# A change to a kernel

A Trainium2 kernel in raw Bass. Each change is traced through the code before it is run; then its result is given, and at the end why.

## The inputs

The reference program's inputs, by name, type and shape:

~~~text
x: float32 [625, 768]
src: int32 [10625]
dst: int32 [10625]
edge_type_3: int32 [10625]
edge_type_34: int32 [10625]
node_type_3: int32 [625]
L0_gnn_W_rel: float32 [34, 768, 768]
L0_gnn_W_root: float32 [768, 768]
L0_gnn_b_rgcn: float32 [768]
L0_gnn_W_gcn: float32 [768, 768]
L0_gnn_b_gcn: float32 [768]
L1_gnn_W1: float32 [768, 768]
L1_gnn_b1: float32 [768]
L1_gnn_W2: float32 [768, 768]
L1_gnn_b2: float32 [768]
L2_gnn_node_emb: float32 [3, 128]
L2_gnn_w_rel1: float32 [3, 896, 896]
L2_gnn_w_root1: float32 [896, 896]
L2_gnn_b1: float32 [896]
L2_gnn_w_rel2: float32 [3, 896, 768]
L2_gnn_w_root2: float32 [896, 768]
L2_gnn_b2: float32 [768]
L2_gnn_w_rel3: float32 [3, 768, 768]
L2_gnn_w_root3: float32 [768, 768]
L2_gnn_b3: float32 [768]
L3_gnn_W: float32 [768, 768]
L3_gnn_b: float32 [768]
~~~

## The kernel

This version passes the check below. Parts that the changes do not touch are left out, as marked.

~~~python
from collections import namedtuple
from contextlib import ExitStack
import concourse.bass as bass
from concourse import mybir
ALU = mybir.AluOpType
ACT = mybir.ActivationFunctionType
AX_X = mybir.AxisListType.X
F32 = mybir.dt.float32
F32R = mybir.dt.float32r
F16 = mybir.dt.float16
I32 = mybir.dt.int32
U16 = mybir.dt.uint16
N = 625
NT = 5
NP = N // NT
NPC = NP + 1
NC = NT * NPC
BANK = 512
PART = (NC // 4 * 2 + 2, NC - NC // 4 * 2 - 2)
LEFT = BANK - PART[0]
# ... lines 21 to 23 left out
EP = 125
EC = E // EP
SLOT = 128
LOT = 6
UNIT = 3
UNIT_COLS = UNIT * SLOT
# ... lines 30 to 49 left out
def row_statistics(v, stats, x, k):
    half = x.shape[2] // 2
# ... lines 52 to 54 left out
def row_scales(v, then, dve, inverted, rooted, count, moments, stats, var, rstd, tmp, tiles):
    at = slice(tiles[0], tiles[-1] + 1)
# ... lines 57 to 61 left out
    dve.wait_ge(rooted, count)
    newton_rsqrt(v, then, rstd[:, at], var[:, at], tmp[:, at])
def load_rows(nc, block, sem, source, h, parts, dinv, adj_all, a, ones_f, ones):
# ... lines 65 to 76 left out
    def _(sp):
        rows = source.rearrange("(k p) f -> p k f", p=NP)
        for f in range(fc):
            for part in (slice(0, 112), slice(112, NP)):
                sp.dma_start(chunk(h[part], f), chunk(rows[part], f)).then_inc(loaded[f], 16)
    @block.gpsimd
    def _(pool):
        nc.gpsimd.memset(ones_f[:], 1.0).then_inc(ones_ready, 1)
        pool.wait_ge(ones_ready, 1)
        nc.gpsimd.tensor_copy(ones[:], ones_f[:]).then_inc(ones_ready, 1)
# ... lines 87 to 95 left out
    def _(dve):
# ... lines 97 to 102 left out
        for f in range(fc):
# ... lines 104 to 106 left out
            v.tensor_tensor(chunk(h_lo, f), chunk(h, f), chunk(h_hi, f).bitcast(F32), ALU.subtract).then_inc(split, 1)
# ... lines 108 to 112 left out
def layer_buffers(nc, tag, ctx, width, out_width, mean, relations):
    fc = width // 128
    made = {}
    def sb(name, shape, dt):
        made[name] = ctx.enter_context(nc.sbuf_tensor(f"{tag}_{name}", shape, dt))
    if mean:
        sb("a_raw", [NP, NT, NC], U16)
        sb("ones", [NP, 2], F32R)
# ... lines 121 to 133 left out
    made["ps_g"] = ctx.enter_context(nc.psum_tensor(f"{tag}_ps_g", [128, 2, 2 * BANK], F32))
# ... lines 135 to 138 left out
def layer(nc, block, sem, buffers, index, before, tag, h, parts, a, width, out_width, bias, w_rel, relations,
# ... lines 140 to 143 left out
    half = out_width // 2
# ... lines 145 to 151 left out
    if mean:
        a_raw, ones, inv_rows = (buffers[name] for name in ("a_raw", "ones", "inv_rows"))
# ... lines 154 to 188 left out
    def _(sp):
# ... lines 190 to 203 left out
        if mean:
            with sp.Fori(0, relations) as r:
                sp.wait_ge(a_ready, r + 1)
                sp.dma_start(a_raw[:].rearrange("p k (a c) -> p (k a) c", a=2),
                             adj[bass.ds(r * NT, NT)].rearrange("k a p c -> p (k a) c")).then_inc(a_loaded, 16)
# ... lines 209 to 217 left out
    def _(act):
# ... lines 219 to 223 left out
        def chunk(s, f, to, source, uses, which, k):
            weights(s, f, uses)
            act.wait_ge(which, k)
            nc.scalar.copy(to, source).then_inc(g_hi_ready, 1)
# ... lines 228 to 265 left out
    def _(dve):
        v = nc.vector
        chain = [0]
        def then(ins):
            chain[0] += 1
            ins.then_inc(step, 1)
            dve.wait_ge(step, chain[0])
        def w_low(s, f):
            dve.wait_ge(w_hi_ready, s * fc + f + 1)
            v.tensor_tensor(w_lo[:, f, :], w_raw[:, f % ring, :], w_hi[:, f, :].bitcast(F32),
                            ALU.subtract).then_inc(w_ready, 1)
        def g_low(s, f, source, only=lambda cols: cols):
            dve.wait_ge(g_hi_ready, s * fc + f + 1)
            v.tensor_tensor(only(g_lo[:, f, :]), only(source), only(g_hi[:, f, :].bitcast(F32)),
                            ALU.subtract).then_inc(g_ready, 1)
        def take(s, first, last, relation=None):
            for d in range(NT):
                dve.wait_ge(o_summed, s * NT + d + 1)
                ps = ps_o[0:NP, d % 2, :, 0:half]
                to = (x if into_x else h)[:, d, 0:out_width].rearrange("p (a o) -> p a o", a=2)
# ... lines 286 to 290 left out
                v.scalar_tensor_tensor(to, ps, by, base, ALU.mult, ALU.add).then_inc(o_taken, 1)
# ... lines 292 to 294 left out
        def finish(d):
            rows = h[:, d, 0:out_width]
            if x is None:
                if relu:
# ... lines 299 to 301 left out
                    v.tensor_tensor(h_lo[:, d, 0:out_width], rows, h_hi[:, d, 0:out_width].bitcast(F32),
                                    ALU.subtract).then_inc(rows_split, 1)
# ... lines 304 to 331 left out
        def lower_parts(group):
            for d in group:
                dve.wait_ge(hi_ready, d + 1)
                v.scalar_tensor_tensor(h_lo[:, d, 0:out_width], h[:, d, 0:out_width], 0.0,
                                       h_hi[:, d, 0:out_width].bitcast(F32), ALU.max, ALU.subtract).then_inc(rows_split, 1)
# ... lines 337 to 376 left out
    def _(pe):
        t = nc.tensor
        def products(s):
            for d in range(NT):
# ... lines 381 to 384 left out
                for a_half in range(2):
                    cols = slice(a_half * half, (a_half + 1) * half)
                    for f in range(fc):
# ... lines 388 to 394 left out
                        mm = t.matmul(out, g_lo[:, f, rows], w_hi[:, f, cols], start=False, stop=(f == fc - 1))
                mm.then_inc(o_summed, 1)
        def wait_rows(k):
            pe.wait_ge(rows_split_before, k + 1)
        def over_edges(s):
            for f in range(fc):
# ... lines 401 to 407 left out
                for k in range(NT):
                    if not mean and f == 0 and index > 0:
                        wait_rows(k)
                    for part, rows in enumerate((h_hi, h_lo)):
                        for p in range(2):
                            at, cols = (LEFT, slice(0, PART[0])) if p == 0 else (BANK, slice(PART[0], NC))
                            mm = t.matmul(ps_g[:, buf, at:at + PART[p]], rows[:, k, f * 128:(f + 1) * 128],
                                          a[:, k, cols], start=(k == 0 and part == 0),
                                          stop=(k == NT - 1 and part == 1))
                mm.then_inc(g_summed, 1)
        if root:
            for f in range(fc):
                if f >= 2:
                    pe.wait_ge(g_ready, f - 1)
                for d in range(NT):
# ... lines 423 to 425 left out
                    mm = t.transpose(ps_g[:, f % 2, at:at + NP], h[:, d, f * 128:(f + 1) * 128], ident[0:NP, 0:NP])
                mm.then_inc(g_summed, 1)
            products(0)
        if mean:
            with pe.Fori(0, relations) as r:
                pe.wait_ge(a_ready, r + 2)
                if count_rows:
                    pe.wait_ge(g_ready, step_of(r) * fc)
                    for d in range(NT):
                        for k in range(NT):
                            mm = t.matmul(ps_g[0:NP, 1, 2 * d:2 * d + 2], a[:, k, column(d):column(d) + NP], ones[:],
                                          start=(k == 0), stop=(k == NT - 1))
                    mm.then_inc(rows_counted, 1)
# ... lines 439 to 451 left out
def prepare(nc, tag, types, units, src, dst, etype, x_dram, w_root, bias, w_first, x, h, ident, slot_dst, src_index,
            row_index, row_inv, plan, dinv, rows, sums, spare_rows, node_rows, list_rows, list_now,
# ... lines 454 to 456 left out
    half = width // 2
    tiles = UNIT * units
    chunk = 17
    group = tiles // 6
    per = BANK // EC
    rank_banks = -(-types // per)
    row_cols = 3 * UNIT
    per_row = BANK // row_cols
    part_units = units // 2
    lot_slots = UNIT * SLOT
    absent = 4 * SLOT - 1
# ... lines 468 to 470 left out
    with ExitStack() as ctx:
        def sb(name, shape, dt):
            return ctx.enter_context(nc.sbuf_tensor(f"{tag}_{name}", shape, dt))
        sem = semaphores(nc, tag, ctx)
        raw = sb("raw", [EP, 3, EC], I32)
        key = sb("key", [EP, EC], F16)
        loads = sb("loads", [EP, 2, EC], F16)
        loads_by = sb("loads_by", [EP, 2, EC, SLOT_RUN], F16)
# ... lines 479 to 485 stand in the diff
        ident16 = sb("ident16", [SLOT, SLOT], F16)
        zeros = sb("zeros", [1, 1], F32)
        node_col = sb("node_col", [NP, NT], F32)
        spare = sb("spare", [SLOT, UNIT], F32)
        empty_rows = sb("empty_rows", [SLOT, 128], F32)
        early = sb("early", [SLOT, 6 * types * EC], F16)
        is_key = early[0:EP, 0:types * EC].rearrange("p (k c) -> p k c", c=EC)
        offsets = early[0:EC, types * EC:2 * types * EC].rearrange("p (k c) -> p k c", c=EC)
        diagonal_keys = early[0:types, 2 * types * EC:3 * types * EC].rearrange("p (k c) -> p k c", c=EC)
        bases = early[0:types, 3 * types * EC:4 * types * EC].rearrange("p (k c) -> p k c", c=EC)
        key_iota = early[0:EP, 4 * types * EC:5 * types * EC].rearrange("p (k c) -> p k c", c=EC)
        earlier_keys = early[0:EC, 5 * types * EC:6 * types * EC].rearrange("p (k c) -> p k c", c=EC)
        place = early[0:EP, 4 * types * EC:6 * types * EC].bitcast(F32)
        late = 2 * SLOT * part_units
        is_rank = early[0:NP, 0:late].rearrange("p (b s u) -> p b s u", b=2, u=part_units)
        rank_iotas = early[0:NP, late:late + SLOT * part_units].rearrange("p (s u) -> p s u", u=part_units)
        node_iota = early[:, 6 * types * EC - SLOT * group:6 * types * EC].rearrange("p (s t) -> p s t", t=group)
# ... lines 503 to 517 left out
        tile_flat = sb("is_tile", [SLOT, 2 * tiles * chunk], F16)
        at_slot = slot_flat[0:EP].rearrange("p (b i c s) -> p b i c s", b=2, i=2, c=chunk)
        is_tile = tile_flat[0:EP].rearrange("p (b c t) -> p b c t", b=2, c=chunk)
        node_tile_i = sb("node_tile_i", [SLOT, tiles], I32)
        node_tile = sb("node_tile", [SLOT, tiles], F16)
# ... lines 523 to 529 stand in the diff
        rank_i = sb("rank_i", [NP, NT, units], I32)
        rank_lo = sb("rank_lo", [NP, NT, units], F16)
        rank_hi = sb("rank_hi", [NP, NT, units], F16)
        third_iota = sb("third_iota", [NP, NT, UNIT, units], F16)
        node_number = sb("node_number", [NP, NT, units], F16)
        in_third = is_slot[:].rearrange("p c s -> p (c s)")[0:NP, 0:NT * tiles]\
            .rearrange("p (k t u) -> p k t u", k=NT, t=UNIT)
        load = early[0:NP, 6 * types * EC - SLOT * group:6 * types * EC - SLOT * group + NT * 3 * tiles]\
# ... lines 538 to 557 left out
        bank = ctx.enter_context(nc.psum_tensor(f"{tag}_ps", [SLOT, 8, BANK], F32))
        sums_bank, small_bank = 6, 7
        ps_rank = bank[0:EP, 0:rank_banks, 0:per * EC]
        ps_tile = bank[0:EC, sums_bank, 0:2 * types].rearrange("p (k a) -> p k a", a=2)
        ps_total = bank[0:types, small_bank, 0:2]
        ps_end = bank[0:types, small_bank, 2:4]
        ps_lots = bank[0:2, small_bank, 4:6]
# ... lines 565 to 573 stand in the diff
        def ps_count_rows(k):
# ... lines 575 to 580 stand in the diff
        ends_loaded = sem("ends_loaded")
        x_loaded = [sem(f"x_loaded{k}") for k in range(NT)]
        root_loaded = sem("root_loaded")
        bias_stored = sem("bias_stored")
        root_added = sem("root_added")
# ... lines 586 to 616 left out
        present_ready = sem("present_ready")
        count_ready = sem("count_ready")
# ... lines 619 to 640 left out
        def halves():
            return slice(0, 112), slice(112, NP)
        block = ctx.enter_context(nc.Block())
        @block.sync
        def _(sp):
# ... lines 646 to 650 left out
            sp.dma_start(sums, bias.unsqueeze(0).broadcast_to([N, width])).then_inc(bias_stored, 16)
# ... lines 652 to 663 left out
        def _(pool):
            g = nc.gpsimd
            def count_up(to, pattern, base=0, channel=0):
                g.iota(to, pattern, base=base, channel_multiplier=channel,
                       allow_small_or_imprecise_dtypes=True).then_inc(consts_ready, 1)
            def keep(to, op, pattern, fill):
                g.affine_select(out=to, in_=to, compare_op=op, fill=fill, base=0, pattern=pattern, channel_multiplier=-1)\
                    .then_inc(consts_ready, 1)
            count_up(iota[:], [[1, tiles]])
            g.memset(ones[:], 1.0).then_inc(consts_ready, 1)
            g.memset(lower[:], 1.0).then_inc(consts_ready, 1)
            g.memset(earlier[:], 1.0).then_inc(consts_ready, 1)
# ... lines 676 to 682 stand in the diff
            g.memset(ident[:], 0.0).then_inc(consts_ready, 1)
            g.memset(empty_rows[:], 0.0).then_inc(consts_ready, 1)
            g.memset(zeros[:], 0.0).then_inc(consts_ready, 1)
            count_up(rank_iota[:], [[1, SLOT]], base=-absent)
# ... lines 687 to 690 left out
            keep(ident[:], ALU.not_equal, [[1, SLOT]], 1.0)
            pool.wait_ge(sources_ready, 1)
            pool.wait_ge(rows_stored, 32)
            for j in range(UNIT):
                g.indirect_dma_start(out=e_raw[:, j, :], out_offset=None, in_=rows,
                                     in_offset=bass.IndirectOffsetOnAxis(ap=src_index[:, j:j + 1], axis=0))\
                    .then_inc(first_gathered, 16)
            pool.wait_ge(bias_stored, 16)
            for d in range(NT - 1):
                pool.wait_ge(o_taken, 2 * d + 2)
                g.indirect_dma_start(out=sums, in_=h[:, d, 0:width], in_offset=None, compute_op=ALU.add,
                                     out_offset=bass.IndirectOffsetOnAxis(ap=node_rows[:, d:d + 1], axis=0))\
# ... lines 703 to 706 left out
        def _(act):
# ... lines 708 to 725 left out
            for f in range(fc):
                act.wait_ge(turned, f + 1)
                s.copy(root_g[:, f, 0:4 * NP], bank[:, 2 * (f % 2), 0:4 * NP])
                s.copy(root_g[:, f, 4 * NP:N], bank[:, 2 * (f % 2) + 1, 0:NP]).then_inc(root_g_ready, 1)
# ... lines 730 to 732 left out
            def take(n):
                act.wait_ge(o_summed, n + 1)
                s.copy(h[:, n // 2, n % 2 * half:(n % 2 + 1) * half], bank[0:NP, 4 + n % 2, 0:half]).then_inc(o_taken, 1)
# ... lines 736 to 750 left out
            s.copy(count_rows[:, 4 * NP:N], bank[0:units, 1, 0:NP]).then_inc(count_rows_ready, 1)
# ... lines 752 to 756 left out
        def _(dve):
            v = nc.vector
            chain = [0]
            def then(ins):
                chain[0] += 1
                ins.then_inc(step, 1)
                dve.wait_ge(step, chain[0])
# ... lines 764 to 790 left out
            v.tensor_scalar(bases, diagonal_keys, base[:, 0:1], float(lot_slots), ALU.mult, ALU.mult).then_inc(bases_ready, 1)
# ... lines 792 to 800 left out
            for b0, b1 in ((0, 3), (3, rank_banks - 1), (rank_banks - 1, rank_banks)):
                dve.wait_ge(ranked, b1)
                k0, k1 = b0 * per, min(types, b1 * per)
                cols = (k1 - k0) * EC // (b1 - b0)
# ... lines 805 to 842 left out
            then(v.tensor_scalar(type_row[:], ps_type, float(types - 1), None, ALU.min))
            then(v.tensor_scalar(type_col[:], ps_type_col[:, 0:1], float(types - 1), None, ALU.min))
# ... lines 845 to 852 left out
            then(v.scalar_tensor_tensor(node_of[:], node_tile_i[:], -float(NP), ps_dst, ALU.mult, ALU.add))
            then(v.tensor_copy(node_tile[:], node_tile_i[:]))
            v.tensor_scalar(slot_dst[:, 0:tiles], ps_dst, 0.5, None, ALU.max)
            for k in range(NT):
                ins = v.tensor_scalar(in_tile[:, k, :], node_tile[:], float(k), None, ALU.is_equal)
            then(ins)
            dve.wait_ge(node_iota_ready, 1)
            for n in range(tiles // group):
                if n >= 2:
                    dve.wait_ge(nodes_used, n - 1)
                v.tensor_tensor(is_node[:, n % 2], node_iota,
# ... lines 864 to 876 stand in the diff
            dve.wait_ge(rank_iota_ready, 3)
            def is_rank_of(i):
                k, at = i // 2, slice(i % 2 * part_units, (i % 2 + 1) * part_units)
                if i >= 2:
# ... lines 881 to 889 left out
            then(v.tensor_scalar(third[:], ps_distinct, float(TWO), None, ALU.is_gt))
# ... lines 891 to 894 left out
            then(v.tensor_reduce(deg[:], count[:], AX_X, ALU.add))
# ... lines 896 to 898 left out
            then(v.tensor_scalar(whole_i[:], ps_whole, 1.0 / SLOT, -whole, ALU.mult, ALU.add))
            then(v.scalar_tensor_tensor(whole_lo[:], whole_i[:], -float(SLOT), ps_whole, ALU.mult, ALU.add))
            then(v.tensor_scalar(whole_hi[:], whole_i[:], float(SLOT), None, ALU.mult))
# ... lines 902 to 909 left out
            def rows_of(b, i):
                count_here = min(units, (b + 1) * per_row) - b * per_row
                flat = bank[:, 2 + b, 0:count_here * row_cols].rearrange("p (u a t) -> p u a t", a=3, t=UNIT)
                return slice(b * per_row, b * per_row + count_here), flat[:, :, i, :]
# ... lines 914 to 942 left out
        def _(pe):
            t = nc.tensor
            def keys_of(b):
                return slice(b * per, min(types, (b + 1) * per))
            def ranks(b):
                return bank[0:EP, b, 0:(keys_of(b).stop - keys_of(b).start) * EC]
            def turn(f):
# ... lines 950 to 953 left out
                for d in range(NT):
                    mm = t.transpose(ps_turned(f, d), h[:, d, f * 128:(f + 1) * 128], ident[0:NP, 0:NP])
                mm.then_inc(turned, 1)
            done = [0]
            def root(count):
                for i in range(done[0], done[0] + count):
                    n, f = i // fc, i % fc
                    cols = slice(n % 2 * half, (n % 2 + 1) * half)
                    out = bank[0:NP, 4 + n % 2, 0:half]
# ... lines 963 to 967 left out
                    mm = t.matmul(out, root_g[:, f, n // 2 * NP:(n // 2 + 1) * NP], root_w[:, f, cols],
                                  start=(f == 0), stop=(f == fc - 1))
                    if f == fc - 1:
                        mm.then_inc(o_summed, 1)
                done[0] += count
            def slots(n):
                pe.wait_ge(chunk_ready, n + 1)
                for c in range(chunk):
                    for i in range(2):
                        mm = t.matmul(ps_slot[:, i, 0:tiles], at_slot[:, n % 2, i, c, :], is_tile[:, n % 2, c, :],
                                      start=(n == 0 and c == 0 and i == 0),
                                      stop=(n == EC // chunk - 1 and c == chunk - 1), skip_group_check=True)
                mm.then_inc(chunk_used, 1)
            def counts(n):
                pe.wait_ge(nodes_ready, n + 1)
# ... lines 983 to 990 stand in the diff
                k = i // 2
                for n in range(part_units):
                    u = i % 2 * part_units + n
                    mm = t.matmul(ps_row(u), is_rank[:, i % 2, :, n], load[:, k, :, :, u],
                                  start=(k == 0 and u % per_row == 0), stop=(k == NT - 1 and u in (per_row - 1, units - 1)),
                                  skip_group_check=True)
                mm.then_inc(ranks_used, 1)
            pe.wait_ge(consts_ready, 2)
            for i in range(WARM):
                t.matmul(bank[:, small_bank, 0:4 * SLOT].rearrange("p (a s) -> p a s", a=4), ones[:],
                         ones[:].unsqueeze(1).broadcast_to([SLOT, 4, SLOT]), start=True, stop=True, skip_group_check=True)
            pe.wait_ge(consts_ready, 10)
            pe.wait_ge(keys_ready, 1)
            for k in range(types):
                mm = t.matmul(ps_tile[:, k, :], is_key[:, k, :], ones[0:EP, 0:2], start=True, stop=True, skip_group_check=True)
            mm.then_inc(tiles_summed, 1)
            pe.wait_ge(sums_copied, 1)
# ... lines 1008 to 1014 stand in the diff
            t.matmul(ps_lots, ones[0:types, 0:2], lots[:], start=True, stop=True, skip_group_check=True)\
                .then_inc(lots_summed, 1)
            pe.wait_ge(offsets_ready, 1)
            for b in range(rank_banks):
                t.matmul(ranks(b), ones[0:EC, 0:EP], offsets[:, keys_of(b), :].rearrange("p k c -> p (k c)"),
                         start=False, stop=False, skip_group_check=True)
            pe.wait_ge(bases_ready, 1)
            for b in range(rank_banks):
                t.matmul(ranks(b), ones[0:types, 0:EP], bases[:, keys_of(b), :].rearrange("p k c -> p (k c)"),
                         start=False, stop=True, skip_group_check=True).then_inc(ranked, 1)
            pe.wait_ge(behind_ready, 1)
            t.matmul(ps_type, ones[0:types, 0:units], behind[:], start=True, stop=True, skip_group_check=True)
            t.matmul(ps_type_col, behind[:], ones[0:types, 0:2], start=True, stop=True, skip_group_check=True)\
# ... lines 1028 to 1032 left out
            for n in range(EC // chunk):
                slots(n)
                root(4 if n < EC // chunk - 1 else 6)
            for n in range(tiles // group):
                counts(n)
# ... lines 1038 to 1051 stand in the diff
            pe.wait_ge(iotas_ready, 1)
            pe.wait_ge(root_g_ready, fc)
            for k in range(NT):
                mm = t.matmul(ps_count_rows(k), count[:, k, :], ident16[0:NP, 0:NP], start=True, stop=True,
                              skip_group_check=True)
            mm.then_inc(counts_turned, 1)
            root(5)
            pe.wait_ge(count_rows_ready, 1)
            for k in range(NT):
                mm = t.matmul(ps_whole[:, k, :], count_rows[:, k * NP:(k + 1) * NP], same_type[:], start=True, stop=True,
                              skip_group_check=True)
            mm.then_inc(whole_summed, 1)
# ... lines 1064 to 1072 left out
            t.matmul(ps_first, ones[:], first_list[:].rearrange("p t s -> p (t s)"), start=True, stop=True)\
                .then_inc(first_spread, 1)
            root(10 * fc - done[0])
HALF = NC // 2
# ... lines 1077 to 1081 left out
def add_means(nc, tag, units, w_rel, rows, sums, plan, src_index, slot_dst, row_index, row_inv, targets, node_rows, list_rows,
              list_now, e_raw, w_raw, second):
    width = rows.shape[1]
    fc = width // 128
    half = width // 2
# ... lines 1087 to 1094 left out
    with ExitStack() as ctx:
        def sb(name, shape, dt):
            return ctx.enter_context(nc.sbuf_tensor(f"{tag}_{name}", shape, dt))
# ... lines 1098 to 1100 left out
        pick = sb("pick", [SLOT, UNIT, UNIT_COLS], F32R)
# ... lines 1102 to 1108 left out
        bank = ctx.enter_context(nc.psum_tensor(f"{tag}_ps", [SLOT, 8, BANK], F32))
# ... lines 1110 to 1118 left out
        ones = sb("ones", [EP, EP], F16)
        lower = sb("lower", [EP, EP], F16)
# ... lines 1121 to 1125 left out
        rank = sb("rank", [EP, EC], F32)
# ... lines 1127 to 1151 left out
        before = sb("before", [EP, keys], F32)
# ... lines 1153 to 1197 left out
        def count(eng):
# ... lines 1199 to 1201 left out
        def unit(u):
            return nc.s_assert_within(u, 0, units - 2, skip_runtime_bounds_check_because="units - 1 bounds their number")
        def key_number(k):
            return nc.s_assert_within(k, 0, keys - 1, skip_runtime_bounds_check_because="two keys for each of key_units units")
# ... lines 1206 to 1219 left out
        def tile_number(a):
            return nc.s_assert_within(a, 0, 2 * NT - 1, skip_runtime_bounds_check_because="two halves for each of NT tiles")
        def has_third(eng, u):
            return eng.value_load(plan[0:1, 1, bass.ds(u, 1)], min_val=0, max_val=1)
        def if_third(eng, third, body):
            with eng.If(third):
# ... lines 1226 to 1231 stand in the diff
            per = per_bank(tiles)
            to = bank[:, 3 + i - 2, :] if is_spare(i) else ps_g[:, i % 2, :]
            return to[:, 0:per * tiles * SLOT].rearrange("p (c s) -> p c s", c=per)
        def is_spare(i):
# ... lines 1236 to 1239 left out
        def _(sp):
            def load(u, first):
                kind = sp.value_load(plan[0:1, 0, bass.ds(u, 1)], min_val=0, max_val=w_rel.shape[0] - 1)
                if first:
                    sp.sem_inc(list_loaded, 16)
                else:
                    sp.wait_ge(picked, u)
                    sp.dma_start(list_now[:], targets[bass.ds(u, 1), :].broadcast_to([SLOT, UNIT_COLS]))\
                        .then_inc(list_loaded, 16)
                for f in range(fc):
                    if first:
# ... lines 1251 to 1253 left out
                    sp.dma_start(w_raw[:, f, :], w_rel[bass.ds(kind, 1), f * 128:(f + 1) * 128, :].rearrange("a f o -> f (a o)"))\
# ... lines 1255 to 1261 left out
            with nc.allow_non_contiguous_dma(reason="five node types per partition"):
                sp.dma_start(type_i[:], second.node_types.rearrange("(k p) -> p k", p=NP)).then_inc(types_loaded, 16)
            sp.dma_start(emb_rows[:], second.emb.unsqueeze(0).broadcast_to([NP, emb_count, emb_dim])).then_inc(types_loaded, 16)
            end = count(sp)
# ... lines 1266 to 1269 left out
            with sp.Fori(1, count_passes(sp)) as n:
                p = pass_number(n)
                again_keys = keys_again(sp)
                with sp.Fori(0, kinds_again(sp)) as kind:
                    with sp.Fori(0, tiles_again(sp)) as m:
                        k = key_number(2 * NT * kind + m)
                        sp.wait_ge(key_copied, keys * p + k + 2)
                        sp.dma_start(halves[bass.ds(k, 1), :, :].rearrange("a p c -> p (a c)"),
                                     cnt[:, bass.ds(k, 1), :].rearrange("p a c -> p (a c)")).then_inc(adj_stored, 16)
# ... lines 1279 to 1281 left out
        def _(pool):
# ... lines 1283 to 1285 left out
            def gather(u, n):
                nc.gpsimd.tensor_copy(src_now[:], src_index[:, bass.ds(UNIT * u, UNIT)]).then_inc(index_ready, 1)
# ... lines 1288 to 1292 left out
            def scatter(u, n, third):
                nc.gpsimd.tensor_copy(row_now[:], row_index[:, bass.ds(UNIT * u, UNIT)]).then_inc(index_ready, 1)
# ... lines 1295 to 1321 left out
            nc.gpsimd.memset(ones[:], 1.0).then_inc(consts_ready, 1)
            nc.gpsimd.memset(lower[:], 1.0).then_inc(consts_ready, 1)
# ... lines 1324 to 1409 left out
        def _(dve):
            v = nc.vector
            chain = [0]
            def then(ins):
                chain[0] += 1
                ins.then_inc(step, 1)
                dve.wait_ge(step, chain[0])
# ... lines 1417 to 1434 left out
            def running_counts():
# ... lines 1436 to 1438 left out
                v.tensor_tensor(part_cnt[:, 1:keys], ends[:, 1:keys], ends[:, 0:keys - 1], ALU.subtract).then_inc(counted, 1)
# ... lines 1440 to 1477 left out
            def embeddings():
# ... lines 1479 to 1483 left out
                for t in range(emb_count):
                    for k in range(NT):
                        to = second.h[:, k, width:width + emb_dim]
# ... lines 1487 to 1491 left out
            def columns(n, before=0, where=first_rows):
                is_slot, is_tile = where
                dve.wait_ge(columns_used, n + before + 1)
                at = bass.ds(COLUMNS * n, COLUMNS)
# ... lines 1496 to 1513 left out
            def take_lists(p):
                dve.wait_ge(lists_summed, p + 1)
                v.tensor_scalar(slot_src2[:], ps_b[:, 0:tiles2], 1.0, None, ALU.subtract).then_inc(lists_taken, 1)
                v.tensor_scalar(slot_dst2[:], ps_b[:, tiles2:2 * tiles2], 1.0, None, ALU.subtract).then_inc(lists_taken, 1)
                dve.wait_ge(lists_taken, 2 * p + 2)
                dve.sem_inc(waited, 1)
            def key_onehots(k, b, before=0):
                dve.wait_ge(key_counted, k + before + 1)
                at = slot_src2[:, bass.ds(LOTS * k, LOTS)]
                v.tensor_tensor(is_src[:, b], node_iotas[:], at.unsqueeze(1).broadcast_to([SLOT, NP, LOTS]), ALU.is_equal)
                for j in range(LOTS):
                    ins = v.tensor_scalar(is_dst[:, b, j, :], node_iota[:], slot_dst2[:, bass.ds(LOTS * k + j, 1)], None,
                                          ALU.is_equal)
                ins.then_inc(onehots_ready, 1)
# ... lines 1528 to 1534 stand in the diff
                dve.wait_ge(e_hi_ready, UNIT * u + j + 1)
                v.tensor_tensor(e_lo[:, j, :], e_raw[:, j, :], e_hi[:, j, :].bitcast(F32), ALU.subtract)\
                    .then_inc(e_ready, 1)
            def split_w(u, f):
                dve.wait_ge(w_hi_ready, fc * u + f + 1)
                v.tensor_tensor(w_lo[:, f, :], w_raw[:, f, :], w_hi[:, f, :].bitcast(F32), ALU.subtract)\
                    .then_inc(w_ready, 1)
            def one_unit(u, beside=None, more=True):
                third = has_third(dve, u)
                def split_g(tiles):
                    per = per_bank(tiles)
                    for f in range(0, fc, per):
                        dve.wait_ge(g_hi_ready, fc * u + f + per)
                        at = slice(0, tiles * SLOT)
                        v.tensor_tensor(g_lo[:, f:f + per, at], sums_in_bank(f // per, tiles),
                                        g_hi[:, f:f + per, at].bitcast(F32), ALU.subtract).then_inc(g_ready, per)
# ... lines 1551 to 1593 left out
            with dve.Fori(1, count_passes(dve)) as n:
# ... lines 1595 to 1610 left out
                with dve.Fori(0, kinds_again(dve)) as kind:
                    with dve.Fori(0, tiles_again(dve)) as n:
# ... lines 1613 to 1615 left out
                        for whole, i in ((half_rows, tile_number(n)), (cnt, k)):
                            at = whole[:, bass.ds(i, 1), :].rearrange("p a c -> p (a c)")
# ... lines 1618 to 1622 left out
        def _(pe):
            t = nc.tensor
            def columns(n, before=0, where=first_rows):
                is_slot, is_tile = where
                pe.wait_ge(columns_ready, n + before + 1)
                for c in range(COLUMNS):
                    mm = t.matmul(ps_b[:, 0:2 * tiles2], is_slot[:, c, :], is_tile[:, c, :, :],
                                  start=False, stop=False, skip_group_check=True)
                mm.then_inc(columns_used, 1)
            def count_key(k, b, before=0):
                pe.wait_ge(key_copied, k + before + 1)
                pe.wait_ge(onehots_ready, k + before + 1)
                for j in range(LOTS):
                    mm = t.matmul(ps_b[0:NP, 0:HALF], is_src[:, b, :, j], is_dst[:, b, j, :],
                                  start=(j == 0), stop=(j == LOTS - 1), skip_group_check=True)
                mm.then_inc(key_counted, 1)
            def close_lists():
                t.matmul(ps_b[:, 0:2], zeros[:], zeros[:, 0:2], start=False, stop=True, skip_group_check=True)\
                    .then_inc(lists_summed, 1)
# ... lines 1642 to 1648 stand in the diff
                    for f in range(fc):
                        i = f // per
                        if f % per == 0 and is_spare(i):
                            pe.wait_ge(y_ready, 2 * u + 2)
# ... lines 1653 to 1662 stand in the diff
                    for f in range(fc):
                        if f >= fc - 2 and key_pair is not None:
                            count_key(key_number(2 * key_pair + f - (fc - 2)), f - (fc - 2))
                        pe.wait_ge(g_ready, fc * u + (max(f, 3) if tiles > 2 else f) + 3)
                        pe.wait_ge(w_ready, fc * u + f + 1)
                        for j in range(tiles):
                            at = slice(j * SLOT, (j + 1) * SLOT)
                            for g, w in ((g_hi, w_hi), (g_hi, w_lo), (g_lo, w_hi)):
                                for o0, o1 in (((0, 512), (512, width)) if j % 2 == 0 else ((0, 256), (256, width))):
                                    opens = (j * width + o0) % BANK == 0
                                    mm = t.matmul(ps_y[j][:, o0:o1], g[:, f, at], w[:, f, o0:o1],
                                                  start=(f == 0 and opens and g is g_hi and w is w_hi),
                                                  stop=(f == fc - 1 and g is g_lo), skip_group_check=True)
                        mm.then_inc(w_used, 1)
# ... lines 1677 to 1679 left out
            with pe.Fori(0, 2) as n:
                one_unit(unit(n))
            pe.wait_ge(consts_ready, 6)
            pe.wait_ge(counted, 1)
            t.matmul(ps_b[0:EP, 256:256 + keys], lower[:], part_cnt[:], start=True, stop=True, skip_group_check=True)
            t.matmul(ps_b[0:EP, 256 + keys:256 + 2 * keys], ones[:], part_cnt[:], start=False, stop=True,
                     skip_group_check=True).then_inc(summed, 1)
            with pe.Fori(2, LEAD) as n:
                one_unit(unit(n))
            with pe.Fori(0, list_units) as n:
                one_unit(unit(n + LEAD))
                columns(n)
            close_lists()
            with pe.Fori(0, key_units) as n:
                one_unit(unit(n + lead_units), n)
            with pe.Fori(lead_units + key_units, count(pe)) as n:
                one_unit(unit(n))
# ... lines 1697 to 1706 left out
def gnn_kernel(nc, d, out):
# ... lines 1708 to 1711 left out
    units = slots_of(types0, UNIT) // UNIT
# ... lines 1713 to 1716 left out
    with ExitStack() as ctx:
        x = ctx.enter_context(nc.sbuf_tensor("x_rows", [NP, NT, dim], F32))
        h = ctx.enter_context(nc.sbuf_tensor("h_rows", [NP, NT, wide], F32))
        ident = ctx.enter_context(nc.sbuf_tensor("ident", [128, 128], F32))
        adj_all = ctx.enter_context(nc.sbuf_tensor("adj_all", [NP, NT, NC], U16))
        dinv = ctx.enter_context(nc.sbuf_tensor("dinv", [NP, NT], F32))
        with ExitStack() as part:
            def sb(name, shape, dt):
                return part.enter_context(nc.sbuf_tensor(name, shape, dt))
            slot_dst = sb("s0_slot_dst", [SLOT, UNIT * units], F32)
# ... lines 1727 to 1732 left out
            list_now = sb("list_now", [SLOT, UNIT_COLS], F32)
# ... lines 1734 to 1748 left out
        before = (rows_split, None, 0)
# ... lines 1750 to 1785 left out
~~~

## The check

Each version is built for the chip and then run in the instruction-level simulator with its race detector on. The run must end, and the outputs must be finite and agree with the reference within bounds. A version can fail by a data race, a semaphore race, a deadlock, NaN or inf, wrong values, a read of memory that it has not written, or a refusal by the build. The simulator fills memory that was never written with NaN and refuses most reads of bytes that still belong to an earlier tile.

## Change 1, to the kernel above

~~~diff
--- before.py
+++ after.py
@@ -479,7 +479,7 @@
         iota = sb("iota", [SLOT, tiles], F16)
         rank_iota = sb("rank_iota", [SLOT, SLOT], F16)
         ones = sb("ones", [SLOT, SLOT], F16)
-        lower = sb("lower", [EP, EP], F16)
+        lower = sb("lower", [EP, SLOT], F16)
         upto = sb("upto", [types, types], F16)
         earlier = sb("earlier", [EC, EC], F16)
         diagonal = sb("diagonal", [types, types], F16)
@@ -523,7 +523,10 @@
         node_of = sb("node_of", [SLOT, tiles], F16)
         in_tile = tile_flat[:, 0:NT * tiles].rearrange("p (k t) -> p k t", k=NT)
         is_node = slot_flat[:, 0:2 * SLOT * group].rearrange("p (b s t) -> p b s t", b=2, t=group)
-        present = sb("present", [NP, NT, units], F16)
+        in_lot = sb("in_lot", [NP, UNIT, NT, units], F16)
+        new_in_lot = sb("new_in_lot", [NP, UNIT, NT, units], F16)
+        present = sb("present", [NP, UNIT - 1, NT, units], F16)
+        lot_rank = sb("lot_rank", [NP, UNIT, NT, units], F32)
         count = sb("count", [NP, NT, units], F16)
         count_rows = sb("count_rows", [units, N], F16)
         rank = sb("rank", [NP, NT, units], F32)
@@ -565,9 +568,9 @@
         ps_type = bank[0:units, small_bank, 128:128 + units]
         ps_type_col = bank[0:units, small_bank, 8:10]
         ps_slot = bank[:, sums_bank, :].rearrange("p (i t) -> p i t", i=2)
-        ps_count = bank[:, sums_bank, 0:NT * units]
-        ps_node_rank = bank[0:NP, small_bank, 0:NT * units]
-        ps_distinct = bank[0:1, small_bank, NT * units:(NT + 1) * units]
+        ps_count = bank[:, 1:1 + UNIT, 0:NT * units]
+        per_rank_bank = BANK // units
+        ps_distinct = bank[0:1, small_bank, (UNIT * NT - per_rank_bank) * units:(UNIT * NT - per_rank_bank + 1) * units]
         ps_whole = bank[0:NP, sums_bank, 0:NT * units].rearrange("p (k u) -> p k u", k=NT)
         ps_list = bank[:, 0, 0:2 * SLOT].rearrange("p (a s) -> p a s", a=2)
         ps_first = bank[:, 1, 0:lot_slots]
@@ -575,6 +578,11 @@
             return bank[0:units, 4 * NP * (k // 4) // (4 * NP), (k % 4) * NP:(k % 4 + 1) * NP]
         def ps_turned(f, d):
             return bank[:, 2 * (f % 2) + d // 4, (d % 4) * NP:(d % 4 + 1) * NP]
+        def node_ranks(at):
+            b = at.start // per_rank_bank
+            first = at.start - b * per_rank_bank
+            return bank[:, sums_bank + b, first * units:(first + at.stop - at.start) * units]\
+                .rearrange("p (n u) -> p n u", u=units)
         def ps_row(u):
             return bank[:, 2 + u // per_row, u % per_row * row_cols:(u % per_row + 1) * row_cols]
         type_loaded = sem("type_loaded")
@@ -676,7 +684,7 @@
             g.memset(diagonal[:], 0.0).then_inc(consts_ready, 1)
             g.memset(upto[:], 1.0).then_inc(consts_ready, 1)
             pool.wait_ge(consts_ready, 6)
-            keep(lower[:], ALU.is_gt, [[1, EP]], 0.0)
+            keep(lower[:], ALU.is_gt, [[1, SLOT]], 0.0)
             keep(earlier[:], ALU.is_gt, [[1, EC]], 0.0)
             keep(diagonal[:], ALU.not_equal, [[1, types]], 1.0)
             keep(upto[:], ALU.is_ge, [[1, types]], 0.0)
@@ -864,13 +872,25 @@
                                 node_of[:, n * group:(n + 1) * group].unsqueeze(1).broadcast_to([SLOT, SLOT, group]),
                                 ALU.is_equal).then_inc(nodes_ready, 1)
             dve.wait_ge(nodes_used, tiles // group)
-            by_tile = ps_count[0:NP].rearrange("p (u k) -> p k u", k=NT)
-            v.tensor_scalar(present[:], by_tile, 1.0, None, ALU.min).then_inc(present_ready, 1)
-            v.tensor_copy(count[:], by_tile).then_inc(count_ready, 1)
-            dve.wait_ge(present_ready, 1)
+            by_tile = ps_count[0:NP].rearrange("p j (u k) -> p j k u", k=NT)
+            then(v.tensor_scalar(in_lot[:].rearrange("p j k u -> p j (k u)"), by_tile, 1.0, None, ALU.min))
+            v.tensor_copy(new_in_lot[:, 0], in_lot[:, 0])
+            then(v.tensor_tensor(present[:, 0], in_lot[:, 0], in_lot[:, 1], ALU.max))
+            v.tensor_tensor(new_in_lot[:, 1], present[:, 0], in_lot[:, 0], ALU.subtract)
+            then(v.tensor_tensor(present[:, 1], present[:, 0], in_lot[:, 2], ALU.max))
+            v.tensor_tensor(new_in_lot[:, 2], present[:, 1], present[:, 0], ALU.subtract).then_inc(present_ready, 1)
+            with nc.allow_low_precision(reason="counts up to the slots of a unit, exact in half precision"):
+                v.tensor_reduce(count[:], ps_count[0:NP].rearrange("p j (u k) -> p k u j", k=NT), AX_X, ALU.add)\
+                    .then_inc(count_ready, 1)
             dve.wait_ge(nodes_ranked, 1)
-            by_unit = ps_node_rank.rearrange("p (k u) -> p k u", k=NT)
-            then(v.scalar_tensor_tensor(rank[:], by_unit, -float(absent), present[:], ALU.add, ALU.mult))
+            for n in range(0, UNIT * NT, per_rank_bank):
+                at = slice(n, min(n + per_rank_bank, UNIT * NT))
+                ins = v.scalar_tensor_tensor(lot_rank[:].rearrange("p j k u -> p (j k) u")[:, at], node_ranks(at)[0:NP],
+                                             -float(absent), new_in_lot[:].rearrange("p j k u -> p (j k) u")[:, at],
+                                             ALU.add, ALU.mult)
+            then(ins)
+            then(v.tensor_tensor(rank[:], lot_rank[:, 0], lot_rank[:, 1], ALU.add))
+            then(v.tensor_tensor(rank[:], rank[:], lot_rank[:, 2], ALU.add))
             then(v.tensor_scalar(rank_i[:], rank[:], 1.0 / SLOT, float(absent) / SLOT - whole, ALU.mult, ALU.add))
             then(v.scalar_tensor_tensor(rank_lo[:], rank_i[:], -float(SLOT), rank[:], ALU.mult, ALU.add))
             then(v.tensor_copy(rank_hi[:], rank_i[:]))
@@ -983,8 +1003,8 @@
                 for i in range(group):
                     tile = n * group + i
                     u, j = tile // UNIT, tile % UNIT
-                    mm = t.matmul(ps_count[:, NT * u:NT * (u + 1)], is_node[:, n % 2, :, i], in_tile[:, :, tile],
-                                  start=(j == 0), stop=(j == UNIT - 1), skip_group_check=True)
+                    mm = t.matmul(ps_count[:, j, NT * u:NT * (u + 1)], is_node[:, n % 2, :, i], in_tile[:, :, tile],
+                                  start=True, stop=True, skip_group_check=True)
                 mm.then_inc(nodes_used, 1)
             def invert(i):
                 pe.wait_ge(ranks_ready, i + 1)
@@ -1008,7 +1028,7 @@
             t.matmul(ps_total, tile_sums[:, :, 0], ones[0:EC, 0:2], start=True, stop=True, skip_group_check=True)\
                 .then_inc(totalled, 1)
             for b in range(rank_banks):
-                t.matmul(ranks(b), lower[:], early[0:EP, keys_of(b).start * EC:keys_of(b).stop * EC],
+                t.matmul(ranks(b), lower[:, 0:EP], early[0:EP, keys_of(b).start * EC:keys_of(b).stop * EC],
                          start=True, stop=False, skip_group_check=True)
             pe.wait_ge(lots_ready, 1)
             t.matmul(ps_end, upto[:], lots[:], start=True, stop=True, skip_group_check=True)
@@ -1038,14 +1058,19 @@
                 root(1 if n == 2 else 0)
             pe.wait_ge(present_ready, 1)
             pe.wait_ge(same_ready, 1)
-            t.matmul(ps_node_rank, lower[:], present[:].rearrange("p k u -> p (k u)"), start=True, stop=False,
-                     skip_group_check=True)
-            for k in range(NT - 1):
-                t.matmul(ps_node_rank[:, (k + 1) * units:NT * units].rearrange("p (a u) -> p a u", u=units), ones[0:NP, 0:NP],
-                         present[:, k:k + 1, :].broadcast_to([NP, NT - 1 - k, units]), start=False, stop=(k == NT - 2),
-                         skip_group_check=True)
+            by_lot = new_in_lot[:].rearrange("p j k u -> p (j k) u")
+            blocks = UNIT * NT
+            for n in range(0, blocks, per_rank_bank):
+                at = slice(n, min(n + per_rank_bank, blocks))
+                t.matmul(node_ranks(at), lower[:], by_lot[:, at], start=True, stop=False, skip_group_check=True)
+            for n in range(blocks - 1):
+                for b in range(0, blocks, per_rank_bank):
+                    at = slice(max(b, n + 1), min(b + per_rank_bank, blocks))
+                    if at.start < at.stop:
+                        t.matmul(node_ranks(at), ones[0:NP, :], by_lot[:, n:n + 1, :].broadcast_to([NP, at.stop - at.start, units]),
+                                 start=False, stop=(n == blocks - 2), skip_group_check=True)
             for k in range(NT):
-                mm = t.matmul(ps_distinct, ones[0:NP, 0:1], present[:, k, :], start=(k == 0), stop=(k == NT - 1),
+                mm = t.matmul(ps_distinct, ones[0:NP, 0:1], present[:, UNIT - 2, k, :], start=(k == 0), stop=(k == NT - 1),
                               skip_group_check=True)
             mm.then_inc(nodes_ranked, 1)
             pe.wait_ge(count_ready, 1)
@@ -1226,6 +1251,8 @@
                 body(3)
             with eng.Else():
                 body(2)
+        def reach(j, tiles):
+            return min(j + 1, tiles) * SLOT
         def per_bank(tiles):
             return BANK // (tiles * SLOT)
         def sums_in_bank(i, tiles):
@@ -1528,7 +1555,8 @@
             def make_pick(u):
                 dve.wait_ge(list_loaded, 16 * u + 16)
                 for j in range(UNIT):
-                    ins = v.tensor_scalar(pick[:, j, :], list_now[:], slot_dst[:, bass.ds(UNIT * u + j, 1)], None,
+                    at = slice(0, reach(j, UNIT))
+                    ins = v.tensor_scalar(pick[:, j, at], list_now[:, at], slot_dst[:, bass.ds(UNIT * u + j, 1)], None,
                                           ALU.is_equal)
                 ins.then_inc(picked, 1)
             def split_e(u, j):
@@ -1642,7 +1670,6 @@
             def one_unit(u, key_pair=None):
                 third = has_third(pe, u)
                 def sums_and_products(tiles):
-                    cols = tiles * SLOT
                     pe.wait_ge(picked, u + 1)
                     pe.wait_ge(e_ready, UNIT * u + UNIT)
                     per = per_bank(tiles)
@@ -1653,10 +1680,11 @@
                         elif f % per == 0:
                             pe.wait_ge(g_ready, fc * u + max(i - 3, 0) * per + 2)
                         sums = sums_in_bank(f // per, tiles)[:, f % per, :]
-                        for j in range(UNIT):
+                        for j in reversed(range(UNIT)):
+                            at = slice(0, reach(j, tiles))
                             for part, e in enumerate((e_hi, e_lo)):
-                                mm = t.matmul(sums, e[:, j, f * 128:(f + 1) * 128], pick[:, j, 0:cols],
-                                              start=(j == 0 and part == 0), stop=(j == UNIT - 1 and part == 1))
+                                mm = t.matmul(sums[:, at], e[:, j, f * 128:(f + 1) * 128], pick[:, j, at],
+                                              start=(j == UNIT - 1 and part == 0), stop=(j == 0 and part == 1))
                         if f % per == per - 1:
                             mm.then_inc(g_summed, per)
                     pe.wait_ge(y_ready, 2 * u + 2)
~~~

### Trace

1. Hunks in order.
- `lower` grows from `[EP, EP]` to `[EP, SLOT]`, 125 to 128 columns of F16.
- `present` becomes `[NP, UNIT - 1, NT, units]`; `in_lot`, `new_in_lot` (F16) and `lot_rank` (F32) are new.
- `ps_count` moves from bank 6 to banks 1 to 3, one per lot; `ps_node_rank` becomes `node_ranks(at)` from bank 6 on; `ps_distinct` moves within bank 7.
- The mask `keep(lower...)` covers SLOT columns.
- Vector: the presence, count and rank chain is rewritten.
- PE `counts`: each tile is its own group in bank `1 + j`.
- PE: `lower[:, 0:EP]` for edge ranks; the node-rank matmuls run over 15 blocks.
- `add_means`: `reach`, a narrower `make_pick`, reversed lot order with narrower column spans.

2. Sizes. `rank_iota`, `per_row = 512 // 9 = 56` and `part_units = units // 2` bound little, but `ps_slot` is `(i t)` with `0:tiles` of 256 columns, so tiles = 3·units ≤ 256 and units ≤ 85. The old `ps_distinct` at `NT * units:(NT + 1) * units` needs 6·units ≤ 512, so units ≤ 85 again. `ps_type` ends at 128 + units. `group = tiles // 6` and `part_units` make units even. The `rows_of` flat view and `ps_row` reach bank 2 + (units−1)//56. With units = 84 or less, `per_rank_bank` ≥ 6.

3. Does `node_ranks` stay within banks 6 and 7? 15 blocks over two banks needs `per_rank_bank` ≥ 8, so units ≤ 64. With units = 64, per = 8: at = 0:8 in bank 6, 8:15 in bank 7, 7·64 = 448 columns. `ps_distinct` then starts at (15 − 8)·64 = 448 and ends at 512, exactly fitting. For units from 57 to 64 this fits; for 52 to 56, per = 9 and 6 blocks sit in bank 7. A larger units would index bank 8 and fail at build. `units = slots_of(types0, UNIT) // UNIT` has its inputs left out. The expression `UNIT * NT - per_rank_bank` only makes sense for two banks, so the printed lines favour a size of at most 64.

4. Bank 7 flags: does `ps_distinct`'s start clear a pending group? Its first matmul has `start=(k == 0)`, output partition 0, so the zero region is bank 7 on quadrant 0. The Trainium skill (PSUM) says only bits are cleared, data stays. The node-rank matmuls into bank 7 are all issued before, the last with n = 13, and none follows. So the cleared bits hurt nothing.

5. Node-rank loop. Starts: with per 8, n = 0 writes 0:8 in bank 6 and n = 8 writes 8:15 in bank 7 with `start=True`, each covering its whole used region. Accumulation: n = 0, b = 0 gives 1:8; b = 8 gives 8:15. n = 7: b = 0 gives max(0, 8):8, empty, skipped; b = 8 gives 8:15. n = 13: b = 8 gives 14:15. `at.start // per` gives the correct bank, as 14 // 8 = 1. For bank 6 the last write is n = 6 with `stop=False`; the stop for bank 6 never arrives, since `stop=(n == blocks - 2)` falls on n = 13 only. The PSUM page states `last_mm` has no effect on hardware; `skip_group_check=True` is given. The passing code reads groups in the same spirit, for `ps_node_rank` its columns 0:units got `start=True, stop=False` and were closed only by other columns. Bank 6 here is a region never stopped at all, yet `ps_slot`'s stop is given with i = 0 and 1 at the last c. A simulator that refuses a read of an open group would be the way to fail; the check is skipped by the flag, and the ranks group in the old code left column 0 unclosed too.

6. Operand shapes. `lower[:]` is `[125, 128]`, `by_lot[:, at]` is `[125, 8, units]`, output `[128, 8, units]`: NP = 125 and EP = 125 agree. `ones[0:NP, :]` is 128 columns: output 128 partitions. `by_lot[:, n:n + 1, :]` broadcast is legal as before. `lower` mask: keep where column > partition, else 0; columns 125 to 127 become all ones, and rows 125 to 127 of the result are never read because `node_ranks(at)[0:NP]` is. Indexing a rearranged view `[0:NP]` on dim 0 is plain.

7. Counts: who used banks 1 to 3 before? `ranks(b)` uses banks 0 to `rank_banks − 1`; the loop `(0, 3), (3, rank_banks - 1), (rank_banks - 1, rank_banks)` implies rank_banks ≥ 5 (bank 4 or more). Vector reads these before `slots`, whose chunk data come from vector work afterwards, so `chunk_ready` orders PE behind those reads. But `turn(f)` writes `bank[:, 2 * (f % 2) + d // 4]`: banks 0, 1, 2, 3, read by ScalarE's `s.copy(root_g...)`. Are `counts` ordered after those copies? `root(4)` inside the slots loop reads `root_g`; EC // chunk - 1 rounds of 4 and a last of 6. The waits of `root` are in left-out lines; to multiply `root_g[:, f]` it must wait `root_g_ready` ≥ f + 1 at least, and with more than fc products issued (4 + 6 > fc for fc up to 6, n > 0) all f are covered before `counts`. `pe.wait_ge(root_g_ready, fc)` appears later, before `ps_count_rows`, which writes banks 0 and 1. The i-th product uses f = i % fc, so any run of fc products covers all f. That closes it.

8. Counts: reads of banks 1 to 3 against next writers. `ps_count_rows` is `4 * NP * (k // 4) // (4 * NP)`, banks 0 and 1. Its PE writer waits `count_ready`, which is on the `tensor_reduce`, the last read of `ps_count`; `in_lot` was read earlier on vector with `then`. `invert` writes banks 2 and 3 after `ranks_ready`, later still. Closed.

9. Count start semantics: for tile = 3u + j, `ps_count[:, j, 5u:5u+5]`, `start=True, stop=True`. Each clears bank 1 + j bits and overwrites its five columns; no accumulation follows, data of other columns stays. All columns 0:5·units are written since tiles = 3·units. Bank width 5·64 = 320 ≤ 512. Vector waits `nodes_used ≥ tiles // group` first. PE meanwhile runs `root` in banks 4 and 5, apart.

10. Does bank 6 free up? `ps_slot` in bank 6 is read by vector for `slot_dst`, before `in_tile` and `nodes_ready`. `ps_dst` readers precede, but `v.tensor_scalar(slot_dst[:, 0:tiles], ps_dst, ...)` has no `then`; the in_tile `then` follows on the same in-order engine. Node ranks wait `present_ready`, much later. Bank 7: `ps_type`, `ps_type_col` readers are `then`ed before. After: `ps_whole` in bank 6 is written after `count_rows_ready`, which follows `counts_turned`. Is that ordered behind vector's read of `node_ranks` in bank 6?

11. Old order: `ps_whole` lay in bank 6 and `ps_node_rank` in bank 7, so no conflict existed. New: vector reads `node_ranks` in bank 6, then forms ranks. PE runs `nodes_ranked`, `count_ready`, `iotas_ready`, `root_g_ready`, count transposes, `root(5)`, `count_rows_ready`, `ps_whole`. `count_ready` is incremented before the node-rank reads. So is `ps_whole` behind them? The `pe.wait_ge(iotas_ready, 1)` and the unseen place of the `invert` calls decide.ACT's copies into `count_rows` wait on PE's transposes, and through that wait the path PE → ACT → PE carries nothing from vector beyond what PE knew at its transposes. `o_taken`, on which `root` waits, is incremented by ScalarE. The wait `count_ready` covers VectorE only up to and including the `tensor_reduce` from banks 1 to 3. If `iotas_ready` marks constants, as its place before the first use of `ident16` suggests, nothing printed orders the vector read of bank 6 ahead of the `ps_whole` write in bank 6. The incrementer is in left-out lines.

12. Same-engine reads. `new_in_lot[:, 0]` is followed by `then`s on the in-order engine. `new_in_lot[:, 2]` is read by vector after `nodes_ranked`, itself behind `present_ready`. `present[:, 1]` is `then`ed before PE reads it. In the `in_lot` write the output is `[125, 3, 5·units]` and the input `[125, 3, 5, units]`: equal counts, unequal ranks. Passing matmuls mix ranks (`ps_row(u)` against `load[:, k, :, :, u]`); for a vector instruction the printed lines do not settle it. One PSUM tensor input per vector instruction holds throughout.

13. `add_means`. For tiles = 3: j = 2 writes 0:384 with start, j = 1 0:256, j = 0 0:128 with stop. For tiles = 2: 256, 256, 128. Values: a node new in lot j ranks after all of the earlier lots, so lots 0..j hold at most 128·(j + 1) distinct targets, and skipped columns would be zero. `pick[:, j]` is read exactly over the columns written. The final stop covers 128 of 384 columns without `skip_group_check`; the hardware ignores it, and what the check makes of it is not shown.

14. Weighing. Arithmetic, tile reach and the moved counts hold. The rank-changed vector operand and the partial stop remain open at the builder. The strongest finding is bank 6: the vector engine's `node_ranks` reads come after `count_ready`, and `ps_whole` reuses the bank with no printed wait on them. A data race on that bank is the forecast, with a hidden wait the main route to a pass.

Verdict before the run: it fails with a data race (chance of passing: 40 in 100).

### Result

The version failed with a data race.

~~~text
PsumBankConflict: PSUM bank conflict (core 0): PE WRITE(prep_ps) and the earlier DVE READ(prep_ps) both use PSUM bank 6, partitions 0-31, and nothing orders them: the earlier instruction is DVE instruction #102 and engine PE is only synchronized with DVE instructions through #101.
Prior Instruction I-389 : DVE TensorScalarPtr wait:S[prep_nodes_ranked]>=1 out=[dt.float32@prep_lot_rank_set:[[930, 125], [1, 496]]] in=[dt.float32@prep_ps_set+3072:[[4096, 125], [1, 496]], -511, dt.float16@prep_new_in_lot_set:[[930, 125], [1, 496]]] op0=AluOpType.add reverse0=False op1=AluOpType.mult reverse1=False apply_transpose=False is_tensor_scalar_addr=False is_scalar_tensor_tensor=True is_tensor_tensor_scan=False negate_second_output=False 
Current Instruction I-1048 :  PE Matmult wait:S[prep_count_rows_ready]>=1 out=[dt.float32@prep_ps_set+3072:[[4096, 125], [1, 62]]] in=[dt.float16@prep_same_type_set:[[62, 62], [1, 62]], dt.float16@prep_count_rows_set:[[625, 62], [1, 125]]] start_tensor_calc=True stop_tensor_calc=True tile_size=(64, 128) tile_position=(0, 0) 
~~~

## Trying a fix

Step 11 found it: PE's I-1048 writes `ps_whole` in bank 6 after waiting `prep_count_rows_ready`, while DVE #102 (I-389) reads `node_ranks` there and PE knows DVE only through #101. The repair reports the last of those reads through `present_ready`.

~~~diff
--- before.py
+++ after.py
@@ -889,5 +889,6 @@
                                              -float(absent), new_in_lot[:].rearrange("p j k u -> p (j k) u")[:, at],
                                              ALU.add, ALU.mult)
-            then(ins)
+            ins.then_inc(present_ready, 1)
+            dve.wait_ge(present_ready, 2)
             then(v.tensor_tensor(rank[:], lot_rank[:, 0], lot_rank[:, 1], ALU.add))
             then(v.tensor_tensor(rank[:], rank[:], lot_rank[:, 2], ALU.add))
@@ -1083,4 +1084,5 @@
             root(5)
             pe.wait_ge(count_rows_ready, 1)
+            pe.wait_ge(present_ready, 2)
             for k in range(NT):
                 mm = t.matmul(ps_whole[:, k, :], count_rows[:, k * NP:(k + 1) * NP], same_type[:], start=True, stop=True,
~~~

The second count of `present_ready` comes with the last `lot_rank` write, so both bank reads precede `ps_whole`. It follows `nodes_ranked`, which PE raises after its wait for the first count and before the new wait, so neither a semaphore race nor a cycle is expected. The main risk is a fault hidden behind this one, such as the partial `stop` of the reversed sums in `add_means`; a pass is likelier. Chance of passing: 79 in 100.

The patched version passed the check.

The pass confirms that the added order closes the bank 6 pair; the patched version was not run on a chip. The patch cures the fault and keeps the change. "the last of those reads" is inexact: I-389 is the only `node_ranks` read in bank 6 (496 columns, eight blocks of 62), and the signal sits on the following bank 7 read, so PE waits for one read more than it needs. Another place to mend is `ps_whole` itself, moved to a bank whose readers have finished.

## Why change 1 failed

The message supplies the rule: accesses by two engines to one PSUM bank and quadrant must be ordered. Before the change, the last vector reader of bank 6 ahead of `ps_whole` was the `count` copy that raised `count_ready`, which PE awaits. After it, the vector engine reads `node_ranks` in bank 6 later than the instruction that raises `count_ready`, and no wait of PE ahead of `ps_whole` covers that read. The PSUM page of the Trainium skill makes it a chip hazard too: an overlapping access raises `PSUM_COLLISION` and corrupts reads, and an early write would replace the ranks. Whether the timing overlaps is not run.

The trace in hindsight. The trace's forecast was right. Step 11 decided it. It guessed at `iotas_ready` and at the place of the `invert` calls, and the waits of `root` are in left-out lines; the message confirms that none of them ordered the pair. Step 7's order also leaned on left-out waits in `root`.

Step 13 is false in "read exactly over the columns written": with tiles = 2, `pick[:, 2]` is written over 384 columns and read over 256. The doubts on unequal ranks (step 12) and on partial stops (steps 5 and 13) are settled for build and simulator, since the patched version, which keeps those lines, passed.

To carry over. When a PSUM view moves into a bank that a later view reuses, list the last access to that bank and quadrant on each other engine and check that the next writer waits, directly or through another engine, for an increment on that access or on a later compute instruction or drain of the same engine; a signal raised earlier on the same engine does not cover it.
